# A change to a kernel

A Trainium2 kernel in raw Bass. Each change is traced through the code before it is run; then its result is given, and at the end why.

## The inputs

The reference program's inputs, by name, type and shape:

~~~text
x: float32 [6250, 256]
src: int32 [106250]
dst: int32 [106250]
L0_gnn_W1: float32 [256, 64]
L0_gnn_b1: float32 [64]
L0_gnn_W2: float32 [64, 1024]
L0_gnn_b2: float32 [1024]
L0_ffn_gate_w: float32 [256, 16]
L0_ffn_gate_b: float32 [16]
L0_ffn_w1: float32 [16, 256, 512]
L0_ffn_b1: float32 [16, 512]
L0_ffn_w2: float32 [16, 512, 256]
L0_ffn_b2: float32 [16, 256]
L0_ffn_gamma: float32 [256]
L0_ffn_beta: float32 [256]
~~~

## The kernel

This version passes the check below. Parts that the changes do not touch are left out, as marked.

~~~python
import concourse.bass as bass
from concourse import mybir
from contextlib import ExitStack
P = 128
N, C = 6250, 256
EDGES = 106250
HID = 64
E, F = 16, 512
NT = -(-N // P)
LAST = N - (NT - 1) * P
EPS = 1e-5
EC = EDGES // P
ETAIL = EDGES - EC * P
GC = 32
NCH = 832
# ... lines 16 to 25 left out
GT = 7
# ... lines 27 to 31 left out
NDG = len(DG)
# ... lines 33 to 46 left out
CAP = 6400
MT = (2 * N + E * (P - 1)) // P
XROWS = E * CAP
WCOLS = 2 * C * F // P
W2COLS = C * F // P
W1BUFS = 4
XW = C + 5
XBUFS, OBUFS, HBUFS = 4, 11, 14
SOON, SOON_G, SOLO = 13, 3, 2
XNBUFS = 3
X_AT = E * WCOLS * 4 - 2 * GT * C * 4
TRASH = 2 * NT * P
assert MT <= P and N + P <= CAP
assert sum(n for _, n in DG[:SOON_G + 1]) * 2 * P - E * (P - 1) >= SOON * P and SOON <= E and SOON_G < NDG - 1
assert all((n * DIV_MUL) >> DIV_SHIFT == n // LOD for n in range(PAD_DST + 1)) and HD * LOD == NT * P >= N
assert NG * GC == NCH and NG % 2 == 0 and NGT * GT == NT and sum(n for _, n in DG) == sum(n for _, n in FG) == NT
def build(nc, x, src, dst, gW1, gb1, gW2, gb2, gate_w, gate_b, w1, b1, w2, b2, gamma, beta, out):
    fp32, bf16, fp16 = mybir.dt.float32, mybir.dt.bfloat16, mybir.dt.float16
    i32, u32 = mybir.dt.int32, mybir.dt.uint32
    ALU = mybir.AluOpType
    ACT = mybir.ActivationFunctionType
    AX = mybir.AxisListType
    ds = bass.ds
    ctx = ExitStack()
    with ctx:
        def sb(name, shape, dt):
            return ctx.enter_context(nc.sbuf_tensor(name, shape, dt))
        def sem(name):
            return ctx.enter_context(nc.semaphore(name))
        key_rows = nc.dram_tensor("key_rows", (3, NCH, P), fp16, kind="Internal").ap()
        dis_lin = nc.dram_tensor("dis_lin", (NT * P,), fp32, kind="Internal").ap()
        xs = nc.dram_tensor("xs", (XROWS + P, XW), fp32, kind="Internal").ap()
        ys = nc.dram_tensor("ys", (TRASH + MT * P, C), fp32, kind="Internal").ap()
        W = sb("W", [P, E * WCOLS], fp32)
        XH = sb("XH", [P, NT, C], fp32)
        RB = 14336
        R = sb("R", [P, RB // 4], fp32)
        def carve(base, start):
            at = [start]
            def take(dims, dt):
                size = {fp32: 4, i32: 4, u32: 4, bf16: 2, fp16: 2}[dt]
                n = size
                for d in dims:
                    n *= d
                n = -(-n // 4) * 4
                v = base[:, at[0] // 4:(at[0] + n) // 4]
                if dt != fp32:
                    v = v.bitcast(dt)
                at[0] += n
                if len(dims) == 2:
                    v = v.rearrange("p (a b) -> p a b", a=dims[0])
                elif len(dims) == 3:
                    v = v.rearrange("p (a b c) -> p a b c", a=dims[0], b=dims[1])
                elif len(dims) == 4:
                    v = v.rearrange("p (a b c d) -> p a b c d", a=dims[0], b=dims[1], c=dims[2])
                return v
            return take, at
        EARLY = 4
        EARLY_W2 = EARLY * WCOLS // W2COLS
        take, at = carve(W, EARLY * WCOLS * 4)
# ... lines 107 to 130 left out
        take, at = carve(W, ints)
# ... lines 132 to 137 left out
        take, at = carve(R, 0)
# ... lines 139 to 151 left out
        D_AT = E * W2COLS * 4 + W1BUFS * 2 * F * 4
        take, at = carve(W, D_AT)
# ... lines 154 to 158 left out
        take, at = carve(W, X_AT)
        x_in = take([2, GT, C], fp32)
        take, at = carve(W, X_AT)
        W1S = [take([2, F], fp32) for _ in range(W1BUFS - 1)] + [bra0.rearrange("p a b c -> p (a b c)").rearrange("p (k f) -> p k f", k=2)]
        gamma_bc = take([C], fp32)
        beta_bc = take([C], fp32)
        assert at[0] <= E * WCOLS * 4
        take, at = carve(W, X_AT)
        gW2_rows = take([4 * C], fp32)
        take, at = carve(R, 0)
        zrows = take([XW], fp32)
# ... lines 170 to 172 left out
        assert at[0] <= RB
        take, at = carve(R, XW * 4)
        X3 = take([XBUFS, XW], fp32)
        XT3 = take([2, 2, P], fp32)
        HT3 = take([2, 4, P], fp32)
        ratio = take([XBUFS], fp32)
        denom = take([XBUFS], fp32)
        share = take([XBUFS], fp32)
        first = take([XBUFS], fp32)
        weight = take([XBUFS], fp32)
        home = take([HBUFS], i32)
        O_more = [take([C], fp32) for _ in range(2)]
        assert at[0] <= RB
# ... lines 186 to 191 stand in the diff
        take, at = carve(W, 0)
        y_two = [take([FT, 2, C], fp32) for _ in range(YBUFS)]
# ... lines 194 to 201 left out
        assert at[0] <= X_AT
        ident = sb("ident", [P, P], fp32)
        identb = sb("identb", [P, P], bf16)
        upper = sb("upper", [P, P], bf16)
        onesb = sb("onesb", [P, P], bf16)
        zerob = sb("zerob", [P, P], bf16)
        iota_p = sb("iota_p", [P, 1], fp32)
# ... lines 209 to 215 left out
        take, at = carve(gW2_all, 0)
        Z1 = take([2, C], fp32)
        Z3 = take([2, C], fp32)
        assert at[0] <= 4 * C * 4
        take, at = carve(gW2_all, 0)
        fin_k = take([SOON, E], fp32)
        posk = take([SOON], fp32)
        assert at[0] <= 4 * C * 4
# ... lines 224 to 227 left out
        b1T = sb("b1T", [P, E, 4], fp32)
# ... lines 229 to 233 left out
        assert len(O3) == OBUFS
        ones1 = sb("ones1", [P, 1], fp32)
# ... lines 236 to 241 stand in the diff
        wts = sb("wts", [P, NT], fp32)
        vcol = sb("vcol", [P, 2], fp32)
        th = sb("th", [HID, 1], fp32)
        mv2 = sb("mv2", [P, GT, 2], fp32)
        st2 = sb("st2", [P, GT, 6], fp32)
        logit = sb("logit", [P, GT, E], fp32)
        top = sb("top", [P, GT, 8], fp32)
        topi = sb("topi", [P, GT, 8], u32)
        SLOT = sb("SLOT", [P, NT, 2], fp32)
        oh = sb("oh", [P, 2, GT, E], fp32)
        cnt_in = sb("cnt_in", [P, GT + 1, E], bf16)
        posq = sb("posq", [P, GT, E], fp32)
        prodq = sb("prodq", [P, GT, E], fp32)
# ... lines 255 to 272 stand in the diff
        taken = sb("taken", [P, E], fp32)
        steps16 = sb("steps16", [P, E], fp32)
        PS = ctx.enter_context(nc.psum_tensor("PS", [P, 8, 512], fp32))
        def wt2(e_col, j):
            return W[:, ds(e_col + j * C, C)]
        def load_expert(eng, e, done):
            eng.dma_start(W[:, e * W2COLS:(e + 1) * W2COLS].rearrange("p (j h) -> p j h", j=4),
                          w2[e].rearrange("(j p) h -> p j h", j=4)).then_inc(done, 16)
        weights_in = sem("weights_in")
        def linker(eng, signal, start=0):
            state = [start, 0]
            def link(ins):
                state[1] += 1
                ins.then_inc(signal, 1)
                eng.wait_ge(signal, state[0] + state[1])
            def rebase(base):
                state[0], state[1] = base, 0
# ... lines 290 to 292 left out
        def wait_past(eng, signal, count):
            if not isinstance(count, int) or count > 0:
                eng.wait_ge(signal, count)
# ... lines 296 to 353 left out
        z_ready = sem("z_ready")
        sig_ready = sem("sig_ready")
# ... lines 356 to 362 stand in the diff
        turned1 = sem("turned1")
        affined = sem("affined")
# ... lines 365 to 372 left out
        xn_sent = [sem(f"xn_sent{b}") for b in range(XNBUFS)]
# ... lines 374 to 377 left out
        masked2 = sem("masked2")
        counted = sem("counted")
# ... lines 380 to 385 stand in the diff
        tab_ready = sem("tab_ready")
        tab_turned = sem("tab_turned")
        tables_out = sem("tables_out")
        soon_out = sem("soon_out")
        def x_loads(g):
# ... lines 391 to 405 stand in the diff
        mm2_done = sem("mm2_done")
        ratio_ready = sem("ratio_ready")
        denom_ready = sem("denom_ready")
        share_ready = sem("share_ready")
        first_ready = sem("first_ready")
# ... lines 411 to 414 left out
        o_ready = sem("o_ready")
        o_sent = [sem(f"o_sent{b}") for b in range(OBUFS)]
# ... lines 417 to 422 stand in the diff
            return 16 * (g // YBUFS + 1) + (16 if g == NFG - 1 else 0)
        def stores(g):
# ... lines 425 to 433 left out
        def wait_out(eng, g):
            if g in FADD:
                eng.wait_ge(out_added[FADD.index(g)], 16)
            else:
                eng.wait_ge(out_sent[g % SBUFS], stores(g))
# ... lines 439 to 441 left out
        with nc.Block() as block:
            @block.gpsimd
            def _(pool):
# ... lines 445 to 448 left out
                pool.iota(iota2, pattern=[[1, P], [0, 2]], base=0, channel_multiplier=0,
                          allow_small_or_imprecise_dtypes=True).then_inc(iotas_set, 1)
                made = [0]
                def const(ins):
                    ins.then_inc(consts_set, 1)
                    made[0] += 1
                const(pool.memset(ident[:, :], 0.0))
                const(pool.memset(identb[:, :], 0.0))
                const(pool.memset(zerob[:, :], 0.0))
                pool.wait_ge(consts_set, made[0])
                for m in (identb, ident):
                    const(pool.affine_select(out=m[:, :], in_=m[:, :], compare_op=ALU.not_equal, fill=1.0,
                                             base=0, pattern=[[-1, P]], channel_multiplier=1))
                const(pool.memset(upper[:, :], 1.0))
                const(pool.memset(onesb[:, :], 1.0))
# ... lines 464 to 477 stand in the diff
                                         base=0, pattern=[[1, P]], channel_multiplier=-1))
                const(pool.affine_select(out=rowmask[:, :], in_=rowmask[:, :], compare_op=ALU.is_gt, fill=0.0,
                                         base=LAST, pattern=[[0, 1]], channel_multiplier=-1))
                assert made[0] == N_CONSTS
                link = linker(pool, pool_step)
                pool.iota(colA, pattern=[[1, KA], [0, KB]], base=0, channel_multiplier=0,
                          allow_small_or_imprecise_dtypes=True).then_inc(pool_step, 1)
                pool.iota(colB, pattern=[[0, KA], [1, KB]], base=0, channel_multiplier=0,
                          allow_small_or_imprecise_dtypes=True).then_inc(pool_step, 1)
                pool.iota(colJ, pattern=[[1, NT]], base=0, channel_multiplier=0,
                          allow_small_or_imprecise_dtypes=True).then_inc(pool_step, 1)
                link.state[1] += 3
                link(pool.iota(iota_p[:, :], pattern=[[0, 1]], base=0, channel_multiplier=1,
                               allow_small_or_imprecise_dtypes=True))
                link(nc.gpsimd.tensor_scalar(mA, iota_p[:, :], LOD - 0.5, -4.0, ALU.is_gt, ALU.mult))
                link(nc.gpsimd.tensor_scalar(mB, iota_p[:, :], LOD + KA - 0.5, -4.0, ALU.is_gt, ALU.mult))
                link(nc.gpsimd.tensor_scalar(keyp[:, :], mA, LOD / 4.0, iota_p[:, :], ALU.mult, ALU.add))
                link(nc.gpsimd.tensor_scalar(keyp[:, :], mB, KA / 4.0, keyp[:, :], ALU.mult, ALU.add))
                link(nc.gpsimd.tensor_tensor(mA, mA, mB, ALU.subtract))
                link(nc.gpsimd.tensor_scalar(penA, colA, keyp[:, :], None, ALU.is_equal))
                link(nc.gpsimd.tensor_scalar(penB, colB, keyp[:, :], None, ALU.is_equal))
# ... lines 499 to 507 left out
                nc.gpsimd.tensor_scalar(sel[:, 0:1], iota_p[:, :], HD - 0.5, None, ALU.is_lt).then_inc(tables_set, 1)
                nc.gpsimd.tensor_scalar(sel[:, 1:2], iota_p[:, :], HD - 0.5, None, ALU.is_gt).then_inc(tables_set, 1)
                pool.wait_ge(acc_done, 1)
                nc.gpsimd.memset(zrows, 0.0).then_inc(zrows_set, 1)
                pool.wait_ge(zrows_set, 1)
                nc.gpsimd.memset(zrows[:, C + 2:C + 3], -1.0).then_inc(zrows_set, 1)
                pool.wait_ge(zrows_set, 2)
                nc.gpsimd.memset(zrows[:, C + 4:C + 5], 1.0e6).then_inc(zrows_set, 1)
                def scatter(g, j):
                    rows = LAST if DG[g][0] + j == NT - 1 else P
                    for k in range(2):
                        nc.gpsimd.indirect_dma_start(
                            out=xs[:, :], out_offset=bass.IndirectOffsetOnAxis(ap=slot_i[0:rows, g % XNBUFS, j, k:k + 1], axis=0),
                            in_=xn[0:rows, g % XNBUFS, j, :], in_offset=None).then_inc(xn_sent[g % XNBUFS], 16)
# ... lines 522 to 531 left out
                pool.wait_ge(slots_ready, NDG)
# ... lines 533 to 550 left out
            def _(sp):
# ... lines 552 to 574 left out
                def load_x(g):
                    t, n = DG[g]
                    full = n if g < NDG - 1 else n - 1
# ... lines 578 to 581 left out
                    if g == NDG - 1:
# ... lines 583 to 595 left out
                    load_expert(sp, e, weights_in)
                for g in range(2, NDG):
# ... lines 598 to 612 stand in the diff
                    sp.dma_start(W1S[t % W1BUFS].rearrange("p k f -> p (k f)"),
# ... lines 614 to 619 stand in the diff
                for t in range(MT):
# ... lines 621 to 627 stand in the diff
                        sp.wait_ge(kept_ready, t + 1)
                        sp.wait_ge(home_ready, t + 1)
                        if t + XBUFS == SOON:
                            for b in range(XNBUFS):
# ... lines 632 to 637 stand in the diff
                        sp.dma_start(out[t0 * P:(t0 + n) * P, :].rearrange("(t p) c -> p t c", p=P),
                                     XH[:, t0:t0 + n, :]).then_inc(base_stored, 16)
                sp.wait_ge(mm2_done, MT)
                for b in range(OBUFS):
                    sp.wait_ge(o_sent[b], 16 * ((MT - 1 - b) // OBUFS + 1))
# ... lines 643 to 672 left out
            def _(act):
# ... lines 674 to 681 left out
                act.activation(dhi, hi_i, ACT.Copy).then_inc(dst_split, 1)
                act.wait_ge(dst_ints, 2)
                act.activation(da, tmp_i, ACT.Copy).then_inc(dst_split, 1)
                act.wait_ge(dst_ints, 3)
                act.activation(db, hi_i, ACT.Copy).then_inc(dst_split, 1)
                for s in range(3):
                    act.wait_ge(rows_turned, s + 1)
                    turned = PS[:, B_ROWS + s, :].bitcast(bf16).rearrange("p (b m) -> p b m", m=P)
                    act.activation(rowsT[:, s, 0:BLK - 1, :], turned[:, 0:BLK - 1, :], ACT.Copy).then_inc(rows_copied, 1)
                    act.activation(rowsT[0:64, s, BLK - 1, :], turned[0:64, BLK - 1, :], ACT.Copy).then_inc(rows_copied, 1)
# ... lines 692 to 725 left out
                act.activation(sd[:, :], lnsq, ACT.Copy).then_inc(sq_done, 1)
                act.wait_ge(src_ints, 2)
                act.activation(slo, tmp_i, ACT.Copy).then_inc(src_split, 1)
                act.activation(shi, hi_i, ACT.Copy).then_inc(src_split, 1)
                act.wait_ge(gb2_in, 32)
                act.activation(gW2_sb[:, :].rearrange("h (k j p) -> h k j p", k=2, j=4),
                               gW2_rows[0:HID, :].rearrange("h (k p j) -> h k j p", k=2, j=4), ACT.Copy).then_inc(gW2_turned, 1)
# ... lines 733 to 744 left out
                act.activation(disT[0:HD, :], PS[0:HD, B_DIS, 0:LOD], ACT.Copy).then_inc(dis_copied, 1)
# ... lines 746 to 755 left out
                for n in range(NSLOT):
# ... lines 757 to 760 left out
                    act.activation(masked[0:2 * HD, n % 3, :].rearrange("p (h m) -> p h m", h=2),
                                   PS[0:2 * HD, bank:bank + 2, :], ACT.Relu).then_inc(masked_ready, 1)
# ... lines 763 to 765 left out
                    if n == NSLOT - 8:
                        act.wait_ge(dis_back, 1)
                        act.activation(dis[:, :], PS[:, B_DIS, LOD:LOD + NT], ACT.Copy).then_inc(dis_copied, 1)
# ... lines 769 to 777 left out
                act.activation(vrows[:, :], PS[:, 4, 0:C], ACT.Copy).then_inc(v_rows_copied, 1)
                act.wait_ge(v_turned, 1)
                act.activation(vcol[:, :], PS[:, 2, 0:2], ACT.Copy).then_inc(v_copied, 1)
# ... lines 781 to 800 left out
                def normalise(g):
                    t, n = DG[g]
                    act.wait_ge(norm2, g + 1)
                    if g >= XNBUFS:
                        act.wait_ge(xn_sent[g % XNBUFS], sends(g - XNBUFS))
                    act.activation(xn[:, g % XNBUFS, 0:n, C + 4], tokc[:, t:t + n], ACT.Copy)
                    def copy_turned(b):
# ... lines 808 to 811 left out
                        act.activation(xnT[:, 2 * b:2 * b + m], PS[:, 6, 0:m * C].rearrange("p (j k m) -> p j k m", j=m, k=2),
                                       ACT.Copy).then_inc(turned2_read, 1)
                    for j in range(n):
                        act.activation(xn[:, g % XNBUFS, j, 0:C], XH[:, t + j, :], ACT.Identity, bias=nmr[:, t + j:t + j + 1],
# ... lines 816 to 833 left out
                for g in range(2, NDG):
                    root2(g)
                    normalise(g)
# ... lines 837 to 852 stand in the diff
                                   ).then_inc(ratio_ready, 1)
                def relu(t, e):
                    u = t % 2
# ... lines 856 to 863 stand in the diff
                    b = t % XBUFS
                    act.wait_ge(first_ready, t + 1)
# ... lines 866 to 884 stand in the diff
                act.activation(warm[:, 1:2], ones1[:, :], ACT.Sqrt)
# ... lines 886 to 903 left out
            def _(pe):
# ... lines 905 to 912 left out
                pe.wait_ge(consts_set, N_CONSTS)
                pe.wait_ge(dst_split, 4)
                for s, values in enumerate((dlo, da, db)):
                    turned = PS[:, B_ROWS + s, :].bitcast(bf16).rearrange("p (b m) -> p b m", m=P)
                    for b in range(BLK):
                        cols = min(P, NCH - b * P)
# ... lines 919 to 928 left out
                nc.tensor.transpose(PS[0:LOD, B_G, 0:HD], degT[0:HD, :], ident[0:HD, 0:HD]).then_inc(deg_turned, 1)
                pe.wait_ge(dis_ready, 1)
                nc.tensor.transpose(PS[0:HD, B_DIS, 0:LOD], disA[0:LOD, :], ident[0:LOD, 0:LOD]).then_inc(dis_turned, 1)
                pe.wait_ge(table_ready, 1)
                pe.wait_ge(tables_set, N_TABLES)
                def rows_of(n):
# ... lines 935 to 939 left out
                    for h in range(2):
                        at = (8 * i + 4 * h) * P
# ... lines 942 to 944 left out
                def values_of(n):
# ... lines 946 to 949 left out
                    for c in range(8):
                        at = 2 * (8 * i + c)
# ... lines 952 to 966 left out
                for n in range(NSLOT):
# ... lines 968 to 972 left out
                    if n == NSLOT - 12:
                        pe.wait_ge(dis_in, 16)
                        pe.wait_ge(dis_copied, 1)
                        nc.tensor.transpose(PS[:, B_DIS, LOD:LOD + NT], disR[0:NT, :], ident[0:NT, 0:NT]).then_inc(dis_back, 1)
# ... lines 977 to 981 left out
                nc.tensor.transpose(PS[:, 7, 0:E * 4], b1_rows[:, :], ident[0:E * 4, 0:E * 4]).then_inc(b1_turned, 1)
# ... lines 983 to 1008 left out
                for k in range(2):
                    for j in range(4):
                        at = (4 * k + j) * P
# ... lines 1012 to 1060 left out
                def prefix(g):
                    t, n = DG[g]
                    pe.wait_ge(counted, g + 1)
                    pe.wait_ge(x_added, GCH[min(g + 1, NDG - 1)][-1] + 1)
# ... lines 1065 to 1095 left out
                for g in range(2, NDG):
                    if g + 2 < NDG:
                        turn1(GCH[g + 2][0])
                    if g + 1 < NDG:
                        back(GCH[g + 1][0])
                    turn2(g, 0)
                    if g + 2 < NDG:
# ... lines 1103 to 1109 left out
                    if g + 1 < NDG:
                        back(GCH[g + 1][1])
# ... lines 1112 to 1137 stand in the diff
                    if t >= 2:
                        pe.wait_ge(relu_act, t - 1)
                    if t >= 2 + SOLO:
# ... lines 1141 to 1147 stand in the diff
                    u = t % 2
                    pe.wait_ge(relu_act, t + 1)
                    if t >= SOLO:
                        pe.wait_ge(relu_dve, t + 1 - SOLO)
                    if t >= 1:
                        pe.wait_ge(o_ready, t)
                    for j in range(4):
                        last = nc.tensor.matmul(PS[:, 6, 0:C], HT3[:, u, j, :], wt2(e * W2COLS, j),
                                                start=(j == 0), stop=(j == 3))
                    last.then_inc(mm2_done, 1)
# ... lines 1158 to 1174 stand in the diff
                        turn_tables()
                down(MT - 1, e_next)
                for g in range(NFG):
# ... lines 1178 to 1181 left out
                    for j in range(n):
                        for k in range(2):
                            last = nc.tensor.matmul(y_sum(g, j), ident[:, :], y_two[g % YBUFS][:, j, k, :],
# ... lines 1185 to 1187 left out
            def _(dve):
# ... lines 1189 to 1193 left out
                link(nc.vector.scalar_tensor_tensor(dlo, hi_i, -float(LOD), dst_i, ALU.mult, ALU.add))
# ... lines 1195 to 1226 left out
                def select(g):
# ... lines 1228 to 1230 left out
                    nc.vector.tensor_scalar(oh_t[0:KT, g % 2, :], keys[0:KT, g % 2, :], keyp[0:KT, :], None,
                                            ALU.is_equal).then_inc(oht_ready, 1)
# ... lines 1233 to 1248 left out
                for g in range(NG):
# ... lines 1250 to 1261 left out
                    for k in range(2):
                        ins = nc.vector.tensor_tensor(weighted[u][:, :, k * NT:(k + 1) * NT, :], oh_hi[u][:, :, 0:NT, :],
# ... lines 1264 to 1313 left out
                def route(g):
# ... lines 1315 to 1323 left out
                    if g >= XNBUFS:
                        dve.wait_ge(xn_sent[u], sends(g - XNBUFS))
# ... lines 1326 to 1339 left out
                    nc.vector.tensor_tensor(cnt_in[:, GT - n:GT, :], oh[:, 0, 0:n], oh[:, 1, 0:n], ALU.add).then_inc(counted, 1)
                def place(g):
# ... lines 1342 to 1346 left out
                    link(nc.vector.tensor_tensor(carry[:, :], AT[g][:, n * E:(n + 1) * E], carry[:, :], ALU.add))
                    dve.sem_inc(prefix_read, 1)
                    for k in range(2):
                        link(nc.vector.tensor_tensor(prodq[:, 0:n, :], oh[:, k, 0:n], posq[:, 0:n, :], ALU.mult))
                        link(nc.vector.tensor_reduce(SLOT[:, t:t + n, k:k + 1].rearrange("p t o -> p (t o)"),
                                                     prodq[:, 0:n, :], AX.X, ALU.add))
# ... lines 1353 to 1361 left out
                def fill_soon():
                    link(nc.vector.tensor_tensor(p16[:, :], carry[:, :], ecap[:, :], ALU.subtract))
                    link(nc.vector.tensor_copy(cnti[:, :], p16[:, :]))
# ... lines 1365 to 1367 left out
                    link(nc.vector.tensor_tensor(fin_k, full.unsqueeze(1).to_broadcast([P, SOON, E]),
                                                 iota16[:, 0:SOON].unsqueeze(2).to_broadcast([P, SOON, E]), ALU.is_le))
                    link(nc.vector.tensor_reduce(et_bc[:, 0:SOON], fin_k, AX.X, ALU.add))
                    dve.sem_inc(soon_out, 1)
# ... lines 1372 to 1378 stand in the diff
                    link(nc.vector.tensor_scalar(p16[:, :], full, float(SOON), None, ALU.min))
                    link(nc.vector.tensor_copy(taken[:, :], p16[:, :]))
                    link(nc.vector.tensor_tensor(taken[:, 1:E], p16[:, 1:E], p16[:, 0:E - 1], ALU.subtract))
                    link(nc.vector.tensor_scalar(steps16[:, :], taken[:, :], -1.0, None, ALU.mult))
                    link(nc.vector.tensor_tensor(steps16[:, 0:E - 1], taken[:, 1:E], taken[:, 0:E - 1], ALU.subtract))
                link(nc.vector.tensor_copy(carry[:, :], ecap[:, :]))
# ... lines 1385 to 1398 left out
                for g in range(2, NDG):
# ... lines 1400 to 1402 left out
                    if g + 1 < NDG:
# ... lines 1404 to 1406 left out
                    if g + 1 < NDG:
                        widest(GCH[g + 1][1])
                    place(g - 1)
                    if g - 1 == SOON_G:
                        fill_soon()
# ... lines 1412 to 1417 stand in the diff
                    link(nc.vector.tensor_copy(cnti[:, :], p16[:, :]))
# ... lines 1419 to 1426 stand in the diff
                def tables_c():
                    link(nc.vector.tensor_reduce(et[:, 0:1], fin16[:, :], AX.X, ALU.add))
                    link(nc.vector.tensor_tensor(nt16[:, :], nt16[:, :], steps16[:, :], ALU.subtract))
# ... lines 1430 to 1476 stand in the diff
                def share_of(t):
                    b = t % XBUFS
# ... lines 1479 to 1483 left out
                    nc.vector.tensor_scalar(weight[:, b:b + 1], first[:, b:b + 1], ratio[:, b:b + 1], share[:, b:b + 1],
                                            ALU.max, ALU.mult).then_inc(weight_ready, 1)
                def base_of(t, e):
                    b = t % XBUFS
# ... lines 1488 to 1491 left out
                    nc.vector.scalar_tensor_tensor(Z3[:, t % 2, :], b2_bc[:, ds(e, 1), :].rearrange("p o c -> p (o c)"),
                                                   weight[:, b:b + 1], Z1[:, t % 2, :], ALU.mult, ALU.add).then_inc(base_ready, 1)
                def weigh_out(t):
                    u, b, o = t % 2, t % XBUFS, t % OBUFS
# ... lines 1496 to 1498 left out
                        dve.wait_ge(o_sent[o], 16 * (t // OBUFS))
                    nc.vector.scalar_tensor_tensor(O3[o], PS[:, 6, 0:C], weight[:, b:b + 1], Z3[:, t % 2, :],
# ... lines 1501 to 1513 stand in the diff
                        if t >= 1:
                            home_of(t + 1)
# ... lines 1516 to 1528 left out
                weigh_out(MT - 1)
# ... lines 1530 to 1545 left out
                def times_gamma(g, lo, hi):
# ... lines 1547 to 1550 left out
                    ins = nc.vector.tensor_tensor(scaled[g % SBUFS][:, lo:hi], y_hat[g % 2][:, lo:hi],
# ... lines 1552 to 1591 left out
~~~

## The check

Each version is built for the chip and then run in the instruction-level simulator with its race detector on. The run must end, and the outputs must be finite and agree with the reference within bounds. A version can fail by a data race, a semaphore race, a deadlock, NaN or inf, wrong values, a read of memory that it has not written, or a refusal by the build. The simulator fills memory that was never written with NaN and refuses most reads of bytes that still belong to an earlier tile. The race detector takes semaphore waits and drains, with what follows from them, as order. Queue order serves between TensorE's matmuls and transposes, except in the row-tile case below; on another engine it does not order a compute instruction's write after an earlier compute instruction's read, whatever the distance. It also counts as data races, when nothing orders them, two engines on one PSUM bank and 32-partition quadrant, reads included; two matmuls from different row tiles of one tiling mode into one bank and quadrant; and two Pool instructions in which different Q7 cores both read or both write the same 16 partitions, the cores being counted from each operand's start partition. A wait on an engine's compute instruction covers its earlier compute instructions. Most reads of SBUF or PSUM bytes last written under another tensor's name are refused, padding included.

## Change 1, to the kernel above

~~~diff
--- before.py
+++ after.py
@@ -186,6 +186,10 @@
         take, at = carve(W, D_AT + 4 * XNBUFS * GT * XW)
         O3 = [take([C], fp32) for _ in range(OBUFS - 4)] + [O_last] + O_more
         assert at[0] <= D_AT + 4 * (XNBUFS * GT * XW + GT * 2 * P)
+        XB_U = (NDG - 3) % XNBUFS
+        take, at = carve(W, D_AT + 4 * XB_U * GT * XW)
+        XB3 = take([XBUFS, 4, C // 4], fp32)
+        assert at[0] <= D_AT + 4 * (XB_U + 1) * GT * XW
         take, at = carve(W, E * W2COLS * 4)
         b2_bc = take([E, C], fp32)
         assert at[0] <= D_AT
@@ -236,6 +240,7 @@
         sd = sb("sd", [P, NT], fp32)
         dis = sb("dis", [P, NT], fp32)
         tmpa = sb("tmpa", [P, NT], fp32)
+        tmpb = sb("tmpb", [P, NT], fp32)
         table = sb("table", [P, 2 * HD], fp16)
         sel = sb("sel", [P, 2], fp16)
         keyp = sb("keyp", [P, 1], fp32)
@@ -255,18 +260,16 @@
         carry = sb("carry", [P, E], fp32)
         ecap = sb("ecap", [P, E], fp32)
         slot_i = sb("slot_i", [P, XNBUFS, GT, 2], i32)
-        ends16 = sb("ends16", [P, E], fp32)
-        again = sb("again", [P, MT], fp32)
+        pad_i = sb("pad_i", [1, E], i32)
         cnti = sb("cnti", [P, E], i32)
         nt16 = sb("nt16", [P, E], fp32)
         cum = sb("cum", [P, 2, E], fp32)
         fin16 = sb("fin16", [P, E], fp32)
         p16 = sb("p16", [P, E], fp32)
-        et = sb("et", [P, 6], fp32)
+        et = sb("et", [P, 4], fp32)
         tokc = sb("tokc", [P, NT], fp32)
         trash = sb("trash", [P, MT], fp32)
         et_diag = sb("et_diag", [P, P], bf16)
-        again_diag = table[:, :].bitcast(bf16)
         et_bc = sb("et_bc", [P, P], fp32)
         tile_e = sb("tile_e", [1, P], i32)
         tile_r = sb("tile_r", [1, P], i32)
@@ -356,7 +359,7 @@
         coef_ready = sem("coef_ready")
         b1_turned = sem("b1_turned")
         B_DEG, B_ACC, B_G, B_ROWS, B_DIS, B_R = 0, 0, 1, 2, 3, 4
-        N_CONSTS = 17
+        N_CONSTS = 16
         N_TABLES = 3
         NSLOT = 4 * NG
         xin_in = [sem("xin_in0"), sem("xin_in1")]
@@ -380,6 +383,7 @@
         prefixed = sem("prefixed")
         prefix_read = sem("prefix_read")
         slots_ready = sem("slots_ready")
+        pads_ready = sem("pads_ready")
         pads_in = sem("pads_in")
         zrows_set = sem("zrows_set")
         rstd2 = sem("rstd2")
@@ -391,15 +395,18 @@
             return 16 * (g // 2 + 1) + (16 if g == NDG - 1 else 0)
         def sends(g):
             return 16 * 2 * sum(DG[h][1] for h in range(g % XNBUFS, g + 1, XNBUFS))
+        def pad_row(eng, e):
+            row = eng.value_load(pad_i[0:1, e:e + 1], min_val=0, max_val=XROWS - P)
+            eng.dma_start(xs[ds(row, P), :], zrows).then_inc(pads_in, 16)
         TA = [PS[:, 2 * u:2 * u + 2, :].rearrange("p b c -> p (b c)").rearrange("p (j k m) -> p j k m", k=2, m=P) for u in range(2)]
         AT = [PS[:, 5, 2 * P:3 * P]] * (NDG - 1) + [PS[:, 7, 2 * P:3 * P]]
         TB = PS[:, 4:6, :].rearrange("p b c -> p (b c)").rearrange("p (t c) -> p t c", c=C)
         x3_in = [sem(f"x3_in{b}") for b in range(XBUFS)]
+        ROWS_IN = 16 * 5
         w1_in = [sem(f"w1_in{b}") for b in range(W1BUFS)]
         rows_in = sem("rows_in")
         b2_in = sem("b2_in")
         x_turned = sem("x_turned")
-        xt_copied = sem("xt_copied")
         mm1_done = sem("mm1_done")
         relu_act = sem("relu_act")
         relu_dve = sem("relu_dve")
@@ -417,6 +424,8 @@
         beta_added = sem("beta_added")
         y_in = [sem(f"y_in{b}") for b in range(YBUFS)]
         y_summed = sem("y_summed")
+        def up_out(u, j):
+            return PS[:, 2 + 2 * u, j * P:(j + 1) * P] if j < 3 else PS[:, 3 + 2 * u, 0:P]
         def y_sum(g, j):
             return PS[:, 4 * (g % 2) + j // 2, (j % 2) * C:(j % 2 + 1) * C]
         def y_loads(g):
@@ -464,14 +473,13 @@
                 const(pool.memset(rowmask[:, :], 1.0))
                 const(pool.memset(ones1[:, :], 1.0))
                 const(pool.memset(cnt_in[:, :, :], 0.0))
-                const(pool.memset(again[:, 0:SOON], 0.0))
                 const(pool.iota(tokc[:, :], pattern=[[2 * P, NT]], base=1, channel_multiplier=2,
                                 allow_small_or_imprecise_dtypes=True))
                 const(pool.iota(trash[:, :], pattern=[[P, MT]], base=TRASH, channel_multiplier=1,
                                 allow_small_or_imprecise_dtypes=True))
                 const(pool.iota(iota16[:, :], pattern=[[1, E]], base=0, channel_multiplier=0,
                                 allow_small_or_imprecise_dtypes=True))
-                const(pool.iota(ecap[:, :], pattern=[[CAP, E]], base=P, channel_multiplier=0,
+                const(pool.iota(ecap[:, :], pattern=[[CAP, E]], base=0, channel_multiplier=0,
                                 allow_small_or_imprecise_dtypes=True))
                 pool.wait_ge(consts_set, made[0])
                 const(pool.affine_select(out=upper[:, :], in_=upper[:, :], compare_op=ALU.is_gt, fill=0.0,
@@ -598,15 +606,17 @@
                     load_x(g)
                     if g == 2:
                         sp.dma_start(b2_bc, b2.rearrange("e c -> (e c)").partition_broadcast(P)).then_inc(b2_in, 16)
-                        sp.wait_ge(zrows_set, 3)
-                        for e in range(E):
-                            sp.dma_start(xs[e * CAP:e * CAP + P, :], zrows).then_inc(pads_in, 16)
-                        sp.dma_start(xs[XROWS:XROWS + P, :], zrows).then_inc(pads_in, 16)
+                sp.wait_ge(zrows_set, 3)
+                sp.dma_start(xs[XROWS:XROWS + P, :], zrows).then_inc(pads_in, 16)
                 sp.wait_ge(soon_out, 3)
                 sp.wait_ge(returned, len(CH))
                 sp.wait_ge(x_added, len(CH))
                 def load(t):
                     row = sp.value_load(tile_r[0:1, t:t + 1], min_val=0, max_val=XROWS)
+                    for a in range(4):
+                        sp.dma_start(XB3[32 * a:32 * a + 32, t % XBUFS],
+                                     xs[ds(row, P), a * (C // 4):(a + 1) * (C // 4)].rearrange("(b i) c -> i b c", b=4)
+                                     ).then_inc(x3_in[t % XBUFS], 16)
                     sp.dma_start(X3[:, t % XBUFS, :], xs[ds(row, P), :]).then_inc(x3_in[t % XBUFS], 16)
                 def load_w1(t):
                     e = sp.value_load(tile_e[0:1, t:t + 1], min_val=0, max_val=E - 1)
@@ -614,6 +624,7 @@
                                  w1[ds(e, 1)].rearrange("o (p k) f -> p (o k f)", k=2)).then_inc(w1_in[t % W1BUFS], 16)
                 for g in range(SOON_G - XNBUFS + 1, SOON_G + 1):
                     sp.wait_ge(xn_sent[g % XNBUFS], sends(g))
+                sp.wait_ge(xn_sent[XB_U], sends(NDG - 3))
                 for t in range(XBUFS):
                     load(t)
                     load_w1(t)
@@ -621,7 +632,7 @@
                     if t + W1BUFS < MT:
                         sp.wait_ge(mm1_done, t + 1)
                         if t + W1BUFS == SOON:
-                            sp.wait_ge(tables_out, 4)
+                            sp.wait_ge(tables_out, 3)
                         load_w1(t + W1BUFS)
                     if t + XBUFS < MT:
                         sp.wait_ge(x_turned, t + 1)
@@ -632,6 +643,10 @@
                                 sp.wait_ge(xn_sent[b], sends(max(g for g in range(NDG) if g % XNBUFS == b)))
                             sp.wait_ge(pads_in, 16 * (E + 1))
                         load(t + XBUFS)
+                    if 2 <= t < 6:
+                        sp.wait_ge(pads_ready, 1)
+                        pad_row(sp, 2 * t - 4)
+                        pad_row(sp, 2 * t - 3)
                     if t >= 68 and t % 4 == 0 and (t - 68) // 4 < len(FADD):
                         t0, n = FG[FADD[(t - 68) // 4]]
                         sp.wait_ge(beta_added, NT)
@@ -837,16 +852,9 @@
                     for q in GCH[g + 2] if g + 2 < NDG else ():
                         affine(q)
                 act.wait_ge(soon_out, 3)
-                def copy_x(t):
-                    u = t % 2
-                    act.wait_ge(x_turned, t + 1)
-                    if t >= 2:
-                        act.wait_ge(mm1_done, t - 1)
-                    act.activation(XT3[:, u], PS[:, u, 0:C].rearrange("p (k m) -> p k m", k=2), ACT.Copy
-                                   ).then_inc(xt_copied, 1)
                 def ratio_of(t):
                     b = t % XBUFS
-                    act.wait_ge(x3_in[b], 16 * (t // XBUFS + 1))
+                    act.wait_ge(x3_in[b], ROWS_IN * (t // XBUFS + 1))
                     if t >= XBUFS:
                         act.wait_ge(weight_ready, t - XBUFS + 1)
                     act.activation(ratio[:, b:b + 1], X3[:, b, C:C + 1], ACT.Exp, bias=X3[:, b, C + 1:C + 2], scale=-1.0
@@ -856,8 +864,8 @@
                     act.wait_ge(mm1_done, t + 1)
                     if t >= 2:
                         act.wait_ge(mm2_done, t - 1)
-                    for j in range(4 if t < SOLO else 2):
-                        last = act.activation(HT3[:, u, j, :], PS[:, 2 + 2 * u + j // 2, (j % 2) * P:(j % 2 + 1) * P], ACT.Relu,
+                    for j in range(4 if t < SOLO else 3):
+                        last = act.activation(HT3[:, u, j, :], up_out(u, j), ACT.Relu,
                                               bias=b1T[:, ds(e, 1), j])
                     last.then_inc(relu_act, 1)
                 def keep(t):
@@ -866,19 +874,21 @@
                     if t >= 2:
                         act.wait_ge(base_ready, t - 1)
                     act.activation(Z1[:, t % 2, :], X3[:, b, 0:C], ACT.Copy, scale=first[:, b:b + 1]).then_inc(kept_ready, 1)
-                copy_x(0)
                 act.activation(warm[:, 0:1], ones1[:, :], ACT.Exp)
                 ratio_of(0)
                 for t in range(MT):
                     if t == SOON:
-                        act.wait_ge(tables_out, 4)
+                        act.wait_ge(tables_out, 3)
                     e = act.value_load(tile_e[0:1, t:t + 1], min_val=0, max_val=E - 1)
-                    if t + 1 < MT:
-                        copy_x(t + 1)
                     relu(t, e)
                     if t + 1 < MT:
                         ratio_of(t + 1)
                     keep(t)
+                    if 2 <= t < 6:
+                        act.wait_ge(pads_ready, 1)
+                        act.wait_ge(zrows_set, 3)
+                        pad_row(act, 4 + 2 * t)
+                        pad_row(act, 5 + 2 * t)
                     if t == 6:
                         act.dma_start(gamma_bc, gamma.partition_broadcast(P)).then_inc(rows_in, 16)
                         act.dma_start(beta_bc, beta.partition_broadcast(P)).then_inc(rows_in, 16)
@@ -1112,26 +1122,16 @@
                     gate(g, 2)
                     gate(g, 3)
                 def turn_tables():
-                    pe.wait_ge(tab_ready, 2)
+                    pe.wait_ge(tab_ready, 1)
                     nc.tensor.transpose(PS[0:1, 7, 0:P], et[:, 0:1], ident[:, :])
                     nc.tensor.transpose(PS[0:1, 7, P:2 * P], et[:, 1:2], ident[:, :])
-                    nc.tensor.matmul(PS[:, 7, 2 * P:3 * P], onesb[:, :], et_diag[:, :], start=True, stop=True)
-                    nc.tensor.matmul(PS[:, 7, 3 * P:4 * P], onesb[:, :], again_diag[:, :], start=True, stop=True).then_inc(tab_turned, 1)
+                    nc.tensor.matmul(PS[:, 7, 2 * P:3 * P], onesb[:, :], et_diag[:, :], start=True, stop=True).then_inc(tab_turned, 1)
                 pe.wait_ge(soon_out, 3)
                 pe.wait_ge(affined, len(CH))
                 pe.wait_ge(x_added, len(CH))
-                def turn_x(t):
-                    u, b = t % 2, t % XBUFS
-                    pe.wait_ge(x3_in[b], 16 * (t // XBUFS + 1))
-                    if t >= 2:
-                        pe.wait_ge(xt_copied, t - 1)
-                    cols = X3[:, b, 0:C].rearrange("p (c k) -> p k c", k=2)
-                    for k in range(2):
-                        last = nc.tensor.transpose(PS[:, u, k * P:(k + 1) * P], cols[:, k, :], ident[:, :])
-                    last.then_inc(x_turned, 1)
                 def up(t):
                     u, b = t % 2, t % W1BUFS
-                    pe.wait_ge(xt_copied, t + 1)
+                    pe.wait_ge(x_turned, t + 1)
                     pe.wait_ge(w1_in[b], 16 * (t // W1BUFS + 1))
                     if t == 1:
                         pe.wait_ge(prefix_read, NDG - 1)
@@ -1141,7 +1141,7 @@
                         pe.wait_ge(relu_dve, t - 1 - SOLO)
                     for j in range(4):
                         for k in range(2):
-                            last = nc.tensor.matmul(PS[:, 2 + 2 * u + j // 2, (j % 2) * P:(j % 2 + 1) * P], W1S[b][:, k, j * P:(j + 1) * P],
+                            last = nc.tensor.matmul(up_out(u, j), W1S[b][:, k, j * P:(j + 1) * P],
                                                     XT3[:, u, k, :], start=(k == 0), stop=(k == 1))
                     last.then_inc(mm1_done, 1)
                 def down(t, e):
@@ -1158,17 +1158,14 @@
                 def expert_of(t):
                     return pe.value_load(tile_e[0:1, t:t + 1], min_val=0, max_val=E - 1)
                 pe.wait_ge(weights_in, 16 * E)
-                turn_x(0)
                 e_next = expert_of(0)
                 for t in range(MT):
                     up(t)
-                    if t + 1 < MT:
-                        turn_x(t + 1)
                     if t == 0:
                         prefix(NDG - 1)
                     if t >= 1:
                         if t == SOON:
-                            pe.wait_ge(tables_out, 4)
+                            pe.wait_ge(tables_out, 3)
                         e_down, e_next = e_next, expert_of(t)
                         down(t - 1, e_down)
                     if t == 4:
@@ -1372,7 +1369,7 @@
                     link(nc.vector.tensor_tensor(fin_k, fin_k, nt16[:, :].unsqueeze(1).to_broadcast([P, SOON, E]), ALU.mult))
                     link(nc.vector.tensor_reduce(posk, fin_k, AX.X, ALU.add))
                     link(nc.vector.tensor_tensor(posk, iota16[:, 0:SOON], posk, ALU.subtract))
-                    link(nc.vector.tensor_scalar(posk, posk, float(P), float(P), ALU.mult, ALU.add))
+                    link(nc.vector.tensor_scalar(posk, posk, float(P), None, ALU.mult))
                     link(nc.vector.scalar_tensor_tensor(posk, et_bc[:, 0:SOON], float(CAP), posk, ALU.mult, ALU.add))
                     nc.vector.tensor_copy(tile_e[:, 0:SOON], et_bc[0:1, 0:SOON]).then_inc(soon_out, 1)
                     nc.vector.tensor_copy(tile_r[:, 0:SOON], posk[0:1, :]).then_inc(soon_out, 1)
@@ -1412,6 +1409,7 @@
                 def last_route():
                     route(NDG - 1)
                     place(NDG - 1)
+                    nc.vector.tensor_copy(pad_i[:, :], carry[0:1, :]).then_inc(pads_ready, 1)
                 def tables_a():
                     link(nc.vector.tensor_tensor(p16[:, :], carry[:, :], ecap[:, :], ALU.subtract))
                     link(nc.vector.tensor_scalar(p16[:, :], p16[:, :], float(P - 1), None, ALU.add))
@@ -1419,8 +1417,6 @@
                     link(nc.vector.tensor_scalar(cnti[:, :], cnti[:, :], LO_BITS, None, ALU.logical_shift_right))
                     link(nc.vector.tensor_copy(nt16[:, :], cnti[:, :]))
                     link(nc.vector.tensor_tensor(nt16[:, :], nt16[:, :], taken[:, :], ALU.subtract))
-                    link(nc.vector.tensor_scalar(ends16[:, :], carry[:, :], 0.0, None, ALU.mult))
-                    link(nc.vector.tensor_tensor(ends16[:, 0:E - 1], carry[:, 1:E], carry[:, 0:E - 1], ALU.subtract))
                 def tables_b():
                     full = cumulate()
                     link(nc.vector.tensor_scalar(fin16[:, :], full, iota_p[:, :], None, ALU.is_le))
@@ -1430,47 +1426,44 @@
                     link(nc.vector.tensor_tensor(p16[:, :], fin16[:, :], nt16[:, :], ALU.mult))
                     link(nc.vector.tensor_reduce(et[:, 2:3], p16[:, :], AX.X, ALU.add))
                     link(nc.vector.scalar_tensor_tensor(et[:, 2:3], iota_p[:, :], taken[:, 0:1], et[:, 2:3], ALU.add, ALU.subtract))
-                    link(nc.vector.tensor_scalar(et[:, 3:4], et[:, 0:1], float(CAP), float(P), ALU.mult, ALU.add))
-                    link(nc.vector.scalar_tensor_tensor(et[:, 5:6], et[:, 2:3], float(P), et[:, 3:4], ALU.mult, ALU.add))
-                    link(nc.vector.tensor_tensor(p16[:, :], fin16[:, :], ends16[:, :], ALU.mult))
-                    link(nc.vector.tensor_reduce(et[:, 4:5], p16[:, :], AX.X, ALU.add))
-                    link(nc.vector.tensor_scalar(et[:, 4:5], et[:, 4:5], carry[:, 0:1], -float(P), ALU.add, ALU.add))
-                    link(nc.vector.tensor_tensor(et[:, 1:2], et[:, 5:6], et[:, 4:5], ALU.min))
-                    link(nc.vector.tensor_tensor(et[:, 5:6], et[:, 5:6], et[:, 1:2], ALU.subtract))
-                    link(nc.vector.tensor_scalar(et[:, 5:6], et[:, 5:6], float(P), None, ALU.min))
+                    link(nc.vector.tensor_scalar(et[:, 3:4], et[:, 0:1], float(CAP), None, ALU.mult))
+                    link(nc.vector.scalar_tensor_tensor(et[:, 1:2], et[:, 2:3], float(P), et[:, 3:4], ALU.mult, ALU.add))
                 def tables_d():
                     link(nc.vector.tensor_scalar(et[:, 3:4], et[:, 0:1], float(E) - 0.5, None, ALU.is_lt))
                     link(nc.vector.tensor_scalar(et[:, 1:2], et[:, 1:2], -float(XROWS), et[:, 3:4], ALU.add, ALU.mult))
                     link(nc.vector.tensor_scalar(et[:, 1:2], et[:, 1:2], float(XROWS), None, ALU.add))
                     link(nc.vector.tensor_scalar(et[:, 0:1], et[:, 0:1], float(E - 1), None, ALU.min))
                     nc.vector.tensor_scalar(et_diag[:, :], identb[:, :], et[:, 0:1], None, ALU.mult).then_inc(tab_ready, 1)
-                    nc.vector.tensor_scalar(again_diag[:, :], identb[:, :], et[:, 5:6], None, ALU.mult).then_inc(tab_ready, 1)
                 def tables_e():
                     m = MT - SOON
                     dve.wait_ge(tab_turned, 1)
                     nc.vector.tensor_copy(tile_e[:, SOON:MT], PS[0:1, 7, 0:m]).then_inc(tables_out, 1)
                     nc.vector.tensor_copy(tile_r[:, SOON:MT], PS[0:1, 7, P:P + m]).then_inc(tables_out, 1)
                     nc.vector.tensor_copy(et_bc[:, SOON:MT], PS[:, 7, 2 * P:2 * P + m]).then_inc(tables_out, 1)
-                    nc.vector.tensor_scalar(again[:, SOON:MT], PS[:, 7, 3 * P:3 * P + m], iota_p[:, :], -1.0e6, ALU.is_gt, ALU.mult
-                                            ).then_inc(tables_out, 1)
+                def turn_x(t):
+                    u, b = t % 2, t % XBUFS
+                    dve.wait_ge(x3_in[b], ROWS_IN * (t // XBUFS + 1))
+                    if t >= 2:
+                        dve.wait_ge(mm1_done, t - 1)
+                    nc.vector.transpose(XT3[:, u].rearrange("p k (b i) -> p k b i", b=4),
+                                        XB3[:, b].rearrange("p b (j k) -> p k b j", k=2)).then_inc(x_turned, 1)
                 def relu(t, e):
                     u = t % 2
                     dve.wait_ge(mm1_done, t + 1)
                     if t >= 2:
                         dve.wait_ge(mm2_done, t - 1)
-                    for j in (2, 3):
-                        last = nc.vector.tensor_scalar(HT3[:, u, j, :], PS[:, 2 + 2 * u + j // 2, (j % 2) * P:(j % 2 + 1) * P],
-                                                       b1T[:, ds(e, 1), j], 0.0, ALU.add, ALU.max)
-                    last.then_inc(relu_dve, 1)
+                    j = 3
+                    nc.vector.tensor_scalar(HT3[:, u, j, :], up_out(u, j),
+                                            b1T[:, ds(e, 1), j], 0.0, ALU.add, ALU.max).then_inc(relu_dve, 1)
                 def home_of(t):
                     b, h = t % XBUFS, t % HBUFS
-                    dve.wait_ge(x3_in[b], 16 * (t // XBUFS + 1))
+                    dve.wait_ge(x3_in[b], ROWS_IN * (t // XBUFS + 1))
                     if t >= XBUFS:
                         dve.wait_ge(kept_ready, t - XBUFS + 1)
                     if t >= HBUFS:
                         dve.wait_ge(o_sent[(t - HBUFS) % OBUFS], 16 * ((t - HBUFS) // OBUFS + 1))
-                    nc.vector.tensor_scalar(first[:, b:b + 1], X3[:, b, C + 2:C + 3], et_bc[:, t:t + 1], again[:, t:t + 1],
-                                            ALU.is_equal, ALU.add).then_inc(first_ready, 1)
+                    nc.vector.tensor_scalar(first[:, b:b + 1], X3[:, b, C + 2:C + 3], et_bc[:, t:t + 1], None, ALU.is_equal
+                                            ).then_inc(first_ready, 1)
                     dve.wait_ge(first_ready, t + 1)
                     nc.vector.tensor_scalar(home[:, h:h + 1], X3[:, b, C + 4:C + 5], first[:, b:b + 1], trash[:, t:t + 1],
                                             ALU.subtract, ALU.min).then_inc(home_ready, 1)
@@ -1501,13 +1494,16 @@
                                                    ALU.mult, ALU.add).then_inc(o_ready, 1)
                 home_of(0)
                 home_of(1)
+                turn_x(0)
                 last_route()
                 dve.wait_ge(b2_in, 16)
                 share_of(0)
                 for t in range(MT):
                     if t == SOON:
-                        dve.wait_ge(tables_out, 4)
+                        dve.wait_ge(tables_out, 3)
                     e = dve.value_load(tile_e[0:1, t:t + 1], min_val=0, max_val=E - 1)
+                    if t + 1 < MT:
+                        turn_x(t + 1)
                     if t >= SOLO:
                         relu(t, e)
                     if t + 1 < MT:
~~~

### Trace

1. Diff, in order.
- `XB3`: four buffers of 1024 bytes per partition in `W`, over slot `XB_U` of `xn`.
- `tmpb` and `pad_i` are added. `ends16`, `again` and `again_diag` go, and `et` shrinks to 4 columns.
- `N_CONSTS` is 16, `ecap` has base 0, and `pads_ready` is new.
- `pad_row` writes 128 rows at a loaded address. Eight run from SP and eight from ACT.
- `ROWS_IN` is 80: each `load` issues four block DMAs and the row DMA.
- `up_out` moves j=2 into bank 2+2u, leaving j=3 in bank 3+2u.
- `copy_x` and the PE `turn_x` go. A DVE transpose writes `XT3` and increments `x_turned`.
- ACT's relu takes j=0..2 and DVE's takes j=3.
- The tables lose the repeated-row mask. `tab_ready` is 1 and `tables_out` is 3.

2. Does `XB3` fit its slot? It takes 4\*256\*4 = 4096 bytes. A slot is 7\*261\*4 = 7308 bytes, so the assert holds. `O3` begins after all three slots.

3. Who last uses that slot? The groups are those congruent to NDG-3 mod 3, and the last is NDG-3. SP waits `xn_sent[XB_U], sends(NDG-3)`, the full count for that slot. The writers of `xn` precede its scatters. `place(NDG-3)` lies in the DVE loop before `home_of(0)`, so the scatter does not depend on anything that SP issues after that wait. No cycle and no later increment of that semaphore remain.

4. Does the transpose give the old matrix? The loads put x[32b+i, 64a+2j+k] at partition 32a+i, block b, column 2j+k. The input view is [128, 2, 4, 32] in order k, b, j. The Trainium skill's VectorE page says that DVE transposes 32×32 blocks independently. Output partition 32a+j, k, 32b+i then holds x[32b+i, 2(32a+j)+k]. The removed code split channels as `(c k)`, so c = 32a+j agrees. Both operands are fp32 in SBUF with three free dimensions.

5. `x3_in` counts. Trip t=0 needs 80, and t=4, reusing buffer 0, needs 160. `load(4)` follows `x_turned >= 1`, `kept_ready >= 1` and `home_ready >= 1`. ACT and DVE have passed their 80 waits by then, and PE no longer waits on `x3_in`. All printed waits use `ROWS_IN`. `XB3[0]` is rewritten only after its transpose completed. At t=112 the same formula gives 80\*29.

6. `XT3` reuse. `turn_x(2)` waits `mm1_done >= 1`, so `up(0)` has finished with half 0. `up(t)` waits `x_turned >= t+1`.

7. Start order. DVE runs `home_of(0)`, `home_of(1)`, `turn_x(0)`, `last_route`. PE runs `up(0)` after `x_turned` 1, then `prefix(NDG-1)`. `turn_x(0)` stands before `last_route`, so the cycle is avoided. `turn_x(1)` follows in trip 0, before `up(1)` needs it. At middle trip t=20, `turn_x(21)` needs `mm1_done` 20, from `up(19)`, while `relu(20)` needs `up(20)`, fed by `turn_x(20)` one trip earlier. At t=112 no new transpose is issued.

8. Does `XT3` overlie bytes another engine still reads? It starts at R byte 1044+4176 = 5220 and ends at 7268. The old writer was ACT, after PE's `x_turned`, which followed every gate matmul. The new DVE write follows SP, which waited `returned`, `x_added` and `soon_out`. These cover the chunk buffers, though not PE's gates of the last group. Where those gates' operand `xnT` lies is in left-out lines. `home_of(0)` already writes R bytes from about 11364 up before `last_route`, and SP writes 1044 to 5220, so neither range can hold `xnT`. The middle range is not settled by the printed lines, and no printed line places `xnT` there.

9. PSUM. `up` writes banks 2,3 or 4,5. ACT reads bank 2+2u; from t=2 DVE reads bank 3+2u. For t=0,1 ACT reads both. `up(4)` needs `relu_dve >= 1`, which is `relu(2)`, and `relu_act >= 3`. Three groups share bank 2+2u, each finished before the next `start`. The Trainium skill's PSUM page says that `first_mm` clears bits, not data, so finished sums survive.

10. HT3. ACT and DVE each wait `mm2_done >= t-1` before writing. `down(t)` waits `relu_act` t+1 and `relu_dve` t-1, the count after `relu(t)`.

11. Pads. `carry` ends at e\*CAP + count. For e=15 the largest start is 96000+6250 = 102250, below XROWS-P = 102272. For the others N+P ≤ CAP holds. Tile starts are e\*CAP+P\*i, and the partial last tile reads at most 127 rows past the count, inside the 128 pad rows. Rows are disjoint from every scatter. The early SOON tiles are full ones, so they do not touch pads.

12. Pad coverage. SP trips 2..5 write experts 0..7 and ACT trips 2..5 write 8..15. With the XROWS block that is 17 DMAs, or 272 = 16\*(E+1). SP asks for this at t=9, after both sets can be issued. `pads_ready` comes before the DVE loop. `pad_i` is written on partition 0 from linked `carry`; the table code does not overwrite it.

13. `zrows` is now read as late as trip 5. `X3` begins after its 1044 bytes, and both issuing engines wait `zrows_set` 3.

14. Pad results. Column C+2 is -1, so `first` is 0. Home becomes min(1e6, trash), the trash row. Ratio is exp(0), finite. Surplus tiles use XROWS, padded too.

15. Tables. `fill_soon` gives e\*CAP + pos\*P, matching base 0. `tables_c` gives the same for later tiles. Values stay below 2^24. One `tab_ready` and three `tables_out` increments match their waits. One const was removed, 17 to 16. `et` uses columns 0..3.

16. Space. About 260 bytes are added and over 500 removed per partition, so growth is negative.

17. End. `y_two` may cover `XB3`, but its loads follow `mm2_done` MT, which implies the last transpose.

18. Forecast: no certain fault appears. The riskiest new access is the DVE write of `XT3` before `last_route`; its order over the old R contents rests on SP's `returned` and `x_added` waits. The `XB3` reuse closes on `sp.wait_ge(xn_sent[XB_U], sends(NDG - 3))`. A pass is expected, with a data race as the leading alternative.

Verdict before the run: it passes the check (chance of passing: 70 in 100).

### Result

The version passed the check.

## Why change 1 passed

A near version failed with a data race:

~~~text
PsumBankConflict: PSUM bank conflict (core 0): DVE READ(PS) and the earlier Activation READ(PS) both use PSUM bank 3, partitions 0-31, and nothing orders them: the earlier instruction is Activation instruction #485 and engine DVE is only synchronized with Activation instructions through #482.
Prior Instruction I-7796 : ACT Activation out=[dt.float32@R_set+2073:[[3584, 128], [1, 128]]] in=[dt.float32@PS_set+1536:[[4096, 128], [1, 128]], dt.float32@b1T_set:R[Activation_tmp_7794][[64, 128], [4, 1]], 1, 0] func=ActivationFunctionType.Relu  update:S[relu_act]++1
[cut]
~~~

From that version to this one:

~~~diff
--- before.py
+++ after.py
@@ -425,4 +425,6 @@
         y_in = [sem(f"y_in{b}") for b in range(YBUFS)]
         y_summed = sem("y_summed")
+        def up_out(u, j):
+            return PS[:, 2 + 2 * u, j * P:(j + 1) * P] if j < 3 else PS[:, 3 + 2 * u, 0:P]
         def y_sum(g, j):
             return PS[:, 4 * (g % 2) + j // 2, (j % 2) * C:(j % 2 + 1) * C]
@@ -864,5 +866,5 @@
                         act.wait_ge(mm2_done, t - 1)
                     for j in range(4 if t < SOLO else 3):
-                        last = act.activation(HT3[:, u, j, :], PS[:, 2 + 2 * u + j // 2, (j % 2) * P:(j % 2 + 1) * P], ACT.Relu,
+                        last = act.activation(HT3[:, u, j, :], up_out(u, j), ACT.Relu,
                                               bias=b1T[:, ds(e, 1), j])
                     last.then_inc(relu_act, 1)
@@ -1140,5 +1142,5 @@
                     for j in range(4):
                         for k in range(2):
-                            last = nc.tensor.matmul(PS[:, 2 + 2 * u + j // 2, (j % 2) * P:(j % 2 + 1) * P], W1S[b][:, k, j * P:(j + 1) * P],
+                            last = nc.tensor.matmul(up_out(u, j), W1S[b][:, k, j * P:(j + 1) * P],
                                                     XT3[:, u, k, :], start=(k == 0), stop=(k == 1))
                     last.then_inc(mm1_done, 1)
@@ -1452,5 +1454,5 @@
                         dve.wait_ge(mm2_done, t - 1)
                     j = 3
-                    nc.vector.tensor_scalar(HT3[:, u, j, :], PS[:, 2 + 2 * u + j // 2, (j % 2) * P:(j % 2 + 1) * P],
+                    nc.vector.tensor_scalar(HT3[:, u, j, :], up_out(u, j),
                                             b1T[:, ds(e, 1), j], 0.0, ALU.add, ALU.max).then_inc(relu_dve, 1)
                 def home_of(t):
~~~

The near version broke where the change splits relu between ACT (`j` 0 to 2) and DVE (`j = 3`). In the near version both used `PS[:, 2 + 2 * u + j // 2, ...]`, so `j` 2 and 3 shared bank 3+2u.

The message shows this for u=0. ACT reads `PS_set+1536`, which is 3\*512 and so bank 3, column 0. It writes `R_set+2073`, which is `HT3` u=0, j=2: 7268/4 + 2\*128. The message does not print the DVE instruction, but the only DVE read of `PS` that the repair alters is `relu`'s read of j=3. Both engines wait on `mm1_done`, but neither waits for the other.

`up_out` moves j=2 to columns 256 to 383 of bank 2+2u and leaves j=3 alone in bank 3+2u. From t=2 on, ACT reads banks 2 and 4 while DVE reads 3 and 5.

For t=0 and 1, ACT still reads both banks. The handover holds because `up(2)` waits `relu_act` 1, and DVE's `relu(2)` waits `mm1_done` 3. `up(4)` waits `relu_act` 3 and `relu_dve` 1 before it writes banks 2 and 3 again.

The rule is that two engines may not use one PSUM bank and quadrant unordered, reads included. It comes from the message, and the Trainium skill's PSUM page states it for the chip as well. Neither version was run on a chip.

The trace in hindsight. The forecast was right. Step 9 decided it: ACT on bank 2+2u, DVE on 3+2u from t=2. It did not write out the handover from ACT's reads of bank 3 at t=0 to DVE's read at t=2. The last step named `XT3` as the riskiest access instead of this bank split.



Steps 3, 8 and 17 rest partly on left-out lines: the earlier waits, where `xnT` lies, and the `y_two` loads. Step 8's "neither range can hold `xnT`" is an inference. The clean run shows that no race was found over `XT3`'s bytes, but not where `xnT` lies. It also settles in the simulator that the DVE transpose and the moved pads give right values.

To carry over. When PSUM evacuation is redivided between ACT and DVE, list the bank that each engine's slices fall in for both halves, and trace the trip where one engine takes over a bank from the other. Disjoint columns of one bank do not make unordered reads safe.
